# A change to a kernel

A Trainium2 kernel in raw Bass for eight cores. Each change is traced through the code before it is run; then its result is given, and at the end why.

## The inputs

From the reference program:

~~~python
kernel_name = 'mk_hybrid_d1_jaxref_1024_1b0abb'
~~~

The reference program's inputs, by name, type and shape, before any split over the cores:

~~~text
L0_attn_a_x: float32 [8, 2048, 1024]
L0_attn_a_Wq: float32 [1024, 1024]
L0_attn_a_Wk: float32 [1024, 1024]
L0_attn_a_Wv: float32 [1024, 1024]
L0_attn_a_Wo: float32 [1024, 1024]
L0_attn_a_bo: float32 [1024]
L0_attn_a_lambda_q1: float32 [64]
L0_attn_a_lambda_k1: float32 [64]
L0_attn_a_lambda_q2: float32 [64]
L0_attn_a_lambda_k2: float32 [64]
L0_attn_a_delta_gain: float32 [8]
L0_attn_a_cos_head_delta: float32 [8]
L0_attn_a_cos_logit_scale_raw: float32 []
L0_attn_a_subln_weight: float32 [128]
L0_attn_b_W_qkv: float32 [1024, 3072]
L0_attn_b_W_o: float32 [1024, 1024]
L0_ffn_kernel: float32 [1024, 1024]
L0_ffn_bias: float32 [1024]
L0_ffn_a: float32 [1024, 16]
L0_ffn_b: float32 [16, 1024]
~~~

## The kernel

This version passes the check below. Parts that the changes do not touch are left out, as marked.

~~~python
import contextlib
import math
from functools import partial
import numpy as np
import concourse.bass as bass
import concourse.mybir as mybir
from concourse.bass_utils import run_bass_kernel_spmd
F32 = mybir.dt.float32
BF16 = mybir.dt.bfloat16
AX = mybir.AxisListType.X
OP = mybir.AluOpType
AF = mybir.ActivationFunctionType
N_CORES = 8
T = 2048
D = 1024
NCH = 8
QT = 512
NQT = T // QT
HA = 8
HB = 16
LAMBDA_INIT = 0.5
COS_MAX = 15.0
ALPHA = 0.5
RMS_EPS = 1e-5
LN_EPS = 1e-5
COS_EPS = 1e-6
EXPB_SHIFT = -4.0
MAGIC = 12582912.0
QA = 256
NKS = 8
E_RING = 4
G_RING = 3
S_RING = 3
EB_RING = 4
QB_RING = 3
T1_RING = (4, 3)
T2_RING = (2, 1)
VA = 129
VB = 65
NTB = T // 128
BY_POOL = (4, 5)
NUA = NQT * 2 * HA
NSA = NUA * NKS
def ap_of(t, offset, dims):
    return bass.AP(t.tensor if isinstance(t, bass.AP) else t, offset, dims)
def cols_bc(ap, n):
    return bass.AP(ap.tensor, ap.offset, [list(ap.ap[0]), list(ap.ap[1]), [0, n]])
def rows_bc(ap, n):
    return bass.AP(ap.tensor, ap.offset, [list(ap.ap[0]), [0, n], list(ap.ap[1])])
def col_bc(ap, n):
    return bass.AP(ap.tensor, ap.offset, [list(ap.ap[0]), [0, n]])
def every(ap, first, pitch, n):
    return bass.AP(ap.tensor, ap.offset + first, [list(ap.ap[0]), [pitch, n]])
def rows_of(dram, b, n=128):
    return ap_of(dram, b * n * D, [[D, n], [1, D]])
def blocks_of(ap, n):
    return bass.AP(ap.tensor, ap.offset, [list(ap.ap[0]), [128, n], [1, 128]])
def w_cols(dram, c0, n):
    return ap_of(dram, c0, [[D, 128], [128 * D, NCH], [1, n]])
def split(ap, n):
    m = ap.ap[1][1] // n
    return bass.AP(ap.tensor, ap.offset, [list(ap.ap[0]), [m, n], [1, m]])
def flat(ap):
    return bass.AP(ap.tensor, ap.offset, [list(ap.ap[0]), [1, ap.ap[1][1] * ap.ap[2][1]]])
def pair_of(ap):
    return bass.AP(ap.tensor, ap.offset, [list(ap.ap[0]), [VA, 2], [1, 128]])
def ring(n, i):
    return i % n, 16 * (i // n + 1)
# ... lines 69 to 72 left out
    def qk(kind, t, h):
        nonlocal g
        seq.append(("grp", kind, g, t, h, len(norms)))
        late.append(len(norms))
        norms.append((kind, g, t, h))
        g += 1
        if len(late) > 1:
            seq.append(("norm", late.pop(0)))
    def v(t, hf, tb):
        nonlocal g
        seq.append(("grp", "v", g, t, hf, tb))
        while late:
            seq.append(("norm", late.pop(0)))
        seq.append(("vout", g, t, hf, tb))
        g += 1
# ... lines 88 to 94 left out
        two = (2 * pair, 2 * pair + 1)
        todo = [(t, hf, tb) for t in two for hf in range(2) for tb in range(4)]
        def next_v():
            t, hf, tb = todo.pop(0)
            v(t, hf, tb)
            if pair == 0 and hf == 1 and tb == 3:
                seq.extend(("dturn", 8 + 4 * t + i, g - 1) for i in range(4))
            if pair == 1:
                seq.append(("quant",))
# ... lines 104 to 124 left out
class Pace:
    def __init__(self):
        self.gens, self.calls, self.clock, self.credit, self.out = [], [], 0, 0.0, []
        self.n_ln = NTB
        self.group_bank, self.n_lora = [], 0
        self.banks = []
        self.turned, self.kept = set(), set()
        self.ln_at, self.f_at, self.l_at = {}, {}, {}
        self.made = set()
        self.o_at = {}
        self.turn_steps = 1
        self.dve, self.room, self.freed, self.gap = [], 0.0, set(), 1
    def put(self, *label):
        self.out.append(label)
    def later(self, steps, fn):
        self.calls.append((self.clock + steps, fn))
    def vector(self, steps, cost, *label, then=None):
        self.later(steps, lambda: self.dve.append((cost, label, then)))
# ... lines 143 to 164 left out
    def take_bank(self):
        name, before = self.banks.pop(0)
        j = len(self.group_bank)
        self.group_bank.append((name, before))
        self.banks.append((name, j))
        return j
# ... lines 171 to 187 left out
    def put_later(self, steps, *label):
        self.later(steps, lambda: self.put(*label))
    def stats_put(self, b, second, hf):
# ... lines 191 to 194 left out
        self.ln_at[b, second] = i
        self.vector(0, 0.3, "ln_ag", b, i, then=lambda: self.later(1, scale))
        def scale():
            self.put("ln_sc", b, i)
            if self.gap and second != "b2":
                self.later(3, apply)
            else:
                self.vector(4, 1.1, "ln_av", b, i, second, then=applied)
        def apply():
            self.put("ln_ap", b, i, second)
            applied()
        def applied():
            if second == "a3":
                self.keep(b, i)
                if b + 4 < NTB:
                    self.put("xload", b + 4)
            else:
                self.turn_ln(b, i)
    def turn_ln(self, b, i):
        self.put("ln_turn", b, i)
        self.later(self.turn_steps, lambda: self.turned.add((b, i)))
    def ffn(self, b, second, stat):
        stage = second[0]
        while (b, self.ln_at.get((b, second))) not in self.turned:
            yield 0
        j = self.take_bank()
        self.l_at[stage, b] = (self.n_lora, j)
        self.n_lora += 1
        for c in range(NCH):
            self.put("l_mm", b, c, j)
            if c < NCH - 1:
                yield 0.3
        self.vector(1, 0.4, "l_cp", b, j, then=lambda: self.freed.add(j))
        yield -0.3
        while j not in self.freed:
            yield 0
        yield from [0] * self.gap
        for hf in range(2):
# ... lines 233 to 239 left out
            if stat:
                self.vector(2, 1, "f_stat", b, hf, j, then=partial(self.stats_put, b, "a3", hf))
            yield -1
            while j not in self.freed:
                yield 0
            yield from [0] * self.gap
    def added(self, b, hf, j, stat):
        self.freed.add(j)
        if hf and stat:
            self.put_later(1, "x2_st", b)
        elif hf:
            self.put_later(1, "out_st", b)
            if b + 4 < NTB:
                self.put_later(1, "xload", b + 4)
    def after_a(self, n):
        last = n == NTB // 2 - 1
        two = (2 * n, 2 * n + 1)
        if n == 0:
            self.put("xload", 2)
            self.put("xload", 3)
        for b in two:
            yield from self.out_proj(b, True)
        if last:
            self.put("wq_load", len(self.group_bank) - 1)
        if two[1] == 11:
            self.put("wk_load", len(self.group_bank) - 1)
        for b in two:
            yield from self.ffn(b, "a2", True)
    def keep(self, b, i):
        self.put("xn3_st" if b // 4 == 2 else "xs_turn", b, i)
        self.kept.add(b)
    def project(self, groups, first):
        for g in range(first, first + len(groups)):
            for c in range(NCH):
                self.put("p_mm", g, c)
                yield 1
                if c == 2 and g > first + 1:
                    self.close(g - 2, groups, first)
            self.put("p_ev", g)
            if groups[g - first][0] == "v":
                self.made.add(groups[g - first])
        for g in (g - 1, g):
            yield 0
            yield 0
            self.close(g, groups, first)
        yield 0
        for b in range(4):
            self.put("xload", b)
    def close(self, g, groups, first):
        e = groups[g - first]
        self.put("p_end", g)
        self.made.add(e)
        if e == ("k", NQT - 1, HA - 1):
            self.put("wo_load", g)
    def after_b(self, t):
        four = range(4 * t, 4 * t + 4)
        for b in four:
            yield from self.out_proj(b, False)
        for b in four:
            yield from self.ffn(b, "b2", False)
PREP_STEPS = range(-2, 62, 4)
def project_order():
    def heads(kind, t):
        return [(kind, t, h) for h in range(HA)]
    def values(t):
        return [("v", t, hf, tb) for hf in range(2) for tb in range(4)]
    ahead = heads("k", 0) + heads("k", 1) + values(0) + heads("q", 0) + heads("q", 1)
    behind = [e for two in zip(values(1), heads("k", 2)) for e in two] + values(2) + heads("q", 2)
    return ahead, behind + heads("k", 3) + values(3) + heads("q", 3)
PACE_A = ((2, 2), (1, 2))
ROOM_A = (1.0, -0.3, 0.1, 0.6, 1.0, 0.1, 0.1, 0.6)
ROOM_LEAST = 0.2
ANY = 1e9
LAST_PAIR = 8
PACE_B = (4.2, 3, 3, 3.4)
def plan_background(blocks):
    p = Pace()
    work = {}
    def step(key, rate, cap, room=ANY):
        p.out = work.setdefault(key, [])
        p.step(rate, cap, room)
    p.banks = [("pB", None)]
    for s in PREP_STEPS:
        work["a", s] = [("prep",)]
    for s in range(NSA + NKS):
        step(("a", s), *PACE_A[s % 2], ROOM_A[s % NKS])
        u = (s - NKS) // NKS
        if u >= 0 and s % NKS == 6 and u % HA == HA - 1 and u < NUA - 1:
            p.gens.append(p.after_a(u // HA))
    ahead, behind = project_order()
    p.banks.insert(0, ("pBc", "tanh"))
    p.turn_steps = 7
    p.gap = 0
    for g in range(len(ahead)):
        if g == LAST_PAIR:
            p.gens.append(p.after_a(NTB // 2 - 1))
        step(("k", g), 6, 6)
    n = 0
    while p.gens or p.calls or p.dve:
        step(("end_k", n), 1e9, 1e9)
        n += 1
    p.n_groups_a = len(p.group_bank)
    p.gap = 1
    p.credit = 0.0
    p.banks = [("pBb", "proj"), ("pBc", "proj")]
    p.gens = [p.project(behind, len(ahead))]
    p.made.update(ahead)
    nb = len(blocks)
    for s in range(nb + 5):
        if s >= 2 and s - 2 < nb:
            t, c, j = blocks[s - 2]
            if j == 4 * t + 3 and c == HB // 2 - 1:
                p.gens.append(p.after_b(t))
        rate = PACE_B[blocks[min(s, nb - 1) if s >= 0 else 0][0]]
        step(("b", s), rate, rate)
        if s + 2 < nb:
            t, c, j = blocks[s + 2]
            while t and not p.made.issuperset([("q", t, c)] + [("v", t, c // 4, tb) for tb in range(4)]):
                step(("b", s), 8, 8)
    for k in range(4):
        p.banks.insert(0, (f"pS{k}", "exp"))
    n = 0
    while p.gens or p.calls or p.dve:
        step(("end_b", n), 1e9, 1e9)
        n += 1
    return p, work
def build_program():
# ... lines 367 to 370 left out
    def dram_in(name, shape):
        di[name] = nc.dram_tensor(name, list(shape), F32, kind="ExternalInput").ap()
# ... lines 373 to 383 left out
    d_out = nc.dram_tensor("out", [T, D], F32, kind="ExternalOutput").ap()
    d_x2t = nc.dram_tensor("x2", [T, D], F32, kind="Internal").ap()
    d_xn3 = nc.dram_tensor("xn3", [T, D], BF16, kind="Internal").ap()
    d_amax = nc.dram_tensor("amax", [128], F32, kind="Internal").ap()
    def sem(name):
        return base.enter_context(nc.semaphore(name))
    def sems(name, n):
        return [sem(f"{name}{i}") for i in range(n)]
    def sb(name, shape, dtype, stack=None):
        return (stack or base).enter_context(nc.sbuf_tensor(name, list(shape), dtype))
    def ps(name, stack, cols=QT):
        return stack.enter_context(nc.psum_tensor(name, [128, cols], F32))
    K = sb("K", (128, HA, T), BF16)
    V = sb("V", (128, 16, HB * VB), BF16)
    Q = sb("Q", (128, HA, T), BF16)
# ... lines 399 to 410 left out
    am = sb("am", (128, 160), F32)
    st = sb("st", (128, NTB, 18), F32)
    nident = sb("nident", (128, 128), BF16)
    Qn2 = sb("Qn", (128, 4, 128), BF16)
# ... lines 415 to 438 left out
    E = [sb(f"E{i}", (128, 2, 2, QA), BF16, s2a) for i in range(E_RING)]
# ... lines 440 to 461 left out
    pS = [base.enter_context(nc.psum_tensor(f"pS{i}", [128, 2, QT], F32)) for i in range(2)]
# ... lines 463 to 473 left out
    def late_v(first):
        return ap_of(Vf, 8 * HB * VB // 2 + first, [list(Vf.ap[0]), [1, QT]])
    def q_tile(t):
        return Q[:, :, QT * t:QT * (t + 1)]
    EB = [xn[1][:, 2 * i:2 * i + 2, :] for i in range(EB_RING)]
# ... lines 479 to 488 left out
    def t1_of(n, t):
        return split(early[n % 4] if t < 2 else late_ro[n % 3], 2)
    def t2_of(n, t):
        return Kf[:, 4 + 2 * (n % 2):6 + 2 * (n % 2), QT:QT + QT // 2] if t < 2 else split(late_ro[3], 2)
    def heads_of_v(b, pitch, n, h0, nh):
        ap = V[:, b, :]
        return bass.AP(ap.tensor, ap.offset + pitch * h0, [list(ap.ap[0]), [pitch, nh], [1, n]])
    seq1, norms, n_grp1 = order_one()
    blocks = [(t, c, j) for t in range(NQT) for c in range(HB // 2) for j in range(4 * t + 4)]
    NB = len(blocks)
    pace, work = plan_background(blocks)
    ln_at, f_at, l_at, o_at = pace.ln_at, pace.f_at, pace.l_at, pace.o_at
    n_late = {k: sum(1 for key in work if key[0] == k) for k in ("end_k", "end_b")}
    ahead, behind = project_order()
# ... lines 503 to 508 left out
    n_pm = sum(1 for e in ahead if e[0] != "v")
    def turned(g):
        n = qk_no[groups2[g]]
        return pYb[n % 2][:, :] if g < len(ahead) else qp[n % QB_RING][:, :]
    def bank2(g):
        if g < len(ahead):
            return bank_of[f"pS{g % 4}"]
        return (pBb, pBc)[g % 2][:, :]
    def qa_unit(u):
        t, qs, h = u // (2 * HA), u // HA % 2, u % HA
        return h, slice(QT * t + QA * qs, QT * t + QA * (qs + 1))
    def on_pe(s):
        return s % 4 == 1
    def pe_gates(s):
        return (s + 2) // 4
    def q_lo(t, j):
        return max(0, 128 * j - QT * t)
    def ln_rows(second, b):
        if second == "a2":
            return xm[b % 2]
        if second == "a3":
            return xm[2 + b % 2]
        return xb2[b % 4]
# ... lines 532 to 536 left out
    consts, ln_ag, ln_rs, ln_ap = (sem(n) for n in ("consts", "ln_ag", "ln_rs", "ln_ap"))
# ... lines 538 to 547 left out
    g3, qb_a, p_ev, ro_w, ro_po = (sem(n) for n in ("g3", "qb_a", "p_ev", "ro_w", "ro_po"))
    pm3, d_perm, d_cs, d_qp = sem("pm3"), sem("d_perm"), sems("d_cs", 4), sems("d_qp", QB_RING)
    def qp_landed(n):
        return 64 * len(range(n, n_pm - 1, -QB_RING))
    vone, wo_po = sem("vone"), sem("wo_po")
    b_s, b_e, b_m, b_y, b_n, b_yt = (sem(n) for n in ("b_s", "b_e", "b_m", "b_y", "b_n", "b_yt"))
    def x_landed(b, stage):
        return 16 * (b // 4 + 1) + {"one": 0, "a": 64, "b": 128}[stage]
    def tensor_program(pe):
        def wait_turned(t):
            if t < 2:
                pe.wait_ge(t_act, 4 * t + 4)
                pe.wait_ge(t_ve, 4 * t + 4)
            else:
                for i in range(4):
                    pe.wait_ge(d_t1[i], 16 * (t - 1))
# ... lines 564 to 566 left out
        for e in seq1:
            if e[0] == "turn":
                b = e[1]
                pe.wait_ge(ln_ap, b + 1)
                for k in range(2):
                    if b:
# ... lines 573 to 614 left out
            def wait_bank():
                if before == "tanh":
                    pe.wait_ge(s_g, NSA)
                elif before == "exp":
                    pe.wait_ge(b_e, NB)
                elif before == "proj":
                    pe.wait_ge(p_ev, len(groups2))
                elif before is not None:
                    pe.wait_ge(bg_ev, before + 1)
# ... lines 624 to 694 left out
        def step_a(s):
            pe.wait_ge(s_g, s + 1)
            pe.matmul(pL[2 * (s % 2) + 1][:, :], nident[:, :], Gt[s % G_RING][:, :], start=False,
                      stop=True, skip_group_check=True).then_inc(s_a, 1)
        def step_d(s):
            u = s // NKS
            h, _ = qa_unit(u)
            if s:
                pe.wait_ge(s_g, s)
            if s % NKS == 0:
                pe.wait_ge(qn, u + 1)
            for jj in range(2):
                j = 2 * (s % NKS) + jj
                m = pe.matmul(pD[:, QA * jj:QA * (jj + 1)], K[:, h, 128 * j:128 * (j + 1)],
                              Qn[u % 2], start=True, stop=True)
            m.then_inc(s_d, 1)
# ... lines 711 to 752 left out
        def project(g, c0, c1):
            e = groups2[g]
            kind, t = e[0], e[1]
            if c0 == 0:
                if g < 4:
                    pe.wait_ge(s_e, NSA)
                elif g < len(ahead):
                    pe.wait_ge(p_ev, g - 3)
                elif g < len(ahead) + 2:
                    pe.wait_ge(bg_ev, pace.n_groups_a)
                else:
                    pe.wait_ge(p_ev, g - 1)
                if kind == "k":
                    pe.wait_ge(d_w[2 + e[2] // 4], 32)
                elif kind == "q":
                    pe.wait_ge(d_w[e[2] // 4], 32)
                else:
                    pe.wait_ge(d_w[4 + e[2]], 32)
                for i in range(4):
                    if t == 2:
                        pe.wait_ge(d_xs[i], 16)
                    else:
                        pe.wait_ge(d_x3[i], 16 * (t + 1))
            for c in range(c0, c1):
                if kind == "v":
                    lhs, rhs = (xs[t][:, c, 128 * e[3]:128 * (e[3] + 1)],
                                wvb[:, c, 512 * e[2]:512 * (e[2] + 1)])
                elif kind == "k":
                    h = e[2]
                    lhs, rhs = wk2[h // 4][:, c, 128 * (h % 4):128 * (h % 4 + 1)], xs[t][:, c, :]
                else:
                    lhs, rhs = Wo[:, c, 128 * e[2]:128 * (e[2] + 1)], xs[t][:, c, :]
                m = pe.matmul(bank2(g), lhs, rhs, start=c == 0, stop=c == NCH - 1)
            if c1 == NCH:
                m.then_inc(g3, 1)
        def exchange(g):
            e = groups2[g]
            if e[0] == "v":
                return
            n = qk_no[e]
            pe.wait_ge(qb_a, n + 1)
            if n == 0:
                pe.wait_ge(d_perm, 16)
            if n < 2:
                pe.wait_ge(yev, 2 * NUA)
            else:
                pe.wait_ge(ro_w, n - 1)
            pe.matmul(turned(g), perm[:, :], qb[n % QB_RING][:, :], start=True, stop=True).then_inc(pm3, 1)
        for g in range(len(ahead)):
            project(g, 0, NCH)
            if g >= 2:
                exchange(g - 2)
            for label in work.get(("k", g), ()):
                background(label)
        for g in (len(ahead) - 2, len(ahead) - 1):
            exchange(g)
        for i in range(n_late["end_k"]):
            for label in work["end_k", i]:
                background(label)
        def step_bs(s):
            t, c, j = blocks[s]
            q0 = q_lo(t, j)
            js, qsl = slice(128 * j, 128 * (j + 1)), slice(q0, QT)
            if s >= 2:
                pe.wait_ge(b_e, s - 1)
            else:
                pe.wait_ge(p_ev, len(ahead) - 2 + 2 * s)
            if j == 0:
                pe.wait_ge(ro_po, qk_no["q", t, c] + 1)
            pe.matmul(pS[s % 2][:, 0, q0:QT], K[0:64, c, js], Q2[t][0:64, c, qsl], start=True, stop=True,
                      tile_position=(0, 0))
            pe.matmul(pS[s % 2][:, 1, q0:QT], K[64:128, c, js], Q2[t][64:128, c, qsl], start=True,
                      stop=True, tile_position=(64, 0)).then_inc(b_s, 1)
        masked = [0]
        def step_by(s):
            t, c, j = blocks[s]
            i = t * (HB // 2) + c
            e = EB[s % EB_RING]
            pe.wait_ge(b_e, s + 1)
            if 128 * j >= QT * t:
                masked[0] += 1
                pe.wait_ge(b_m, masked[0])
            for b in range(q_lo(t, j) // 128, 4):
                k = b // 2
                if j == 0 and b % 2 == 0 and i:
                    pe.wait_ge(b_n, 2 * (i - 1) + k + 1)
                if j == 4 * t and b == 0 and c % 4 == 0:
                    pe.wait_ge(p_ev, groups2.index(("v", t, c // 4, 3)) + 1)
                for hd in range(2):
                    h = 2 * c + hd
                    c0 = 130 * (b % 2) + VB * hd
                    m = pe.matmul(pYb[k][:, c0:c0 + VB], e[:, hd, 128 * b:128 * (b + 1)],
                                  V[:, j, VB * h:VB * (h + 1)],
                                  start=j == 0 and b % 2 == 0 and hd == 0, stop=j == 4 * t + b,
                                  skip_group_check=True)
            m.then_inc(b_y, 1)
        in_b[0] = 1
        pe.wait_ge(ro_w, qk_no["q", 0, HA - 1] + 1)
        pe.wait_ge(vone, 1)
        for s in range(-2, NB + 5):
            first = s >= 2 and s - 2 < NB and blocks[s - 2][2] == 0
            if 0 <= s - 2 < NB and not first:
                step_by(s - 2)
            for label in work.get(("b", s), ()):
                background(label)
            if 0 <= s + 2 < NB:
                step_bs(s + 2)
            if first:
                step_by(s - 2)
        for i in range(n_late["end_b"]):
            for label in work["end_b", i]:
                background(label)
    def vector_program(ve):
        own = [0]
        def mark(inst):
            inst.then_inc(v_own, 1)
            own[0] += 1
        ve.memset(bass.AP(Vb.tensor, Vb.offset + 128, [list(Vb.ap[0]), [HB * VB, 16], [VA, HA]]), 1.0)
        ve.memset(lneps, LN_EPS)
        ve.memset(lntiny, 1e-30)
        ve.memset(mhalf, -0.5)
        ve.memset(shiftb, EXPB_SHIFT)
        ve.memset(mone, -1.0).then_inc(consts, 1)
        def ln_stats(b, hf):
            mark(ve.bn_stats(st[:, b, 6 * hf:6 * hf + 6], x[:, b % 4, 512 * hf:512 * (hf + 1)]))
        def ln_aggr(b):
            ve.wait_ge(v_own, own[0])
            ve.bn_aggr(st[:, b, 12:14], st[:, b, 0:12]).then_inc(ln_ag, 1)
        def quantize():
# ... lines 882 to 908 left out
            ve.wait_ge(v_own, own[0])
            mark(ve.scalar_tensor_tensor(rowsc[:, :], scaled, qscale[:, 1:2], unscaled, OP.mult, OP.add))
            for hf in (1, 0):
                if hf == 0:
# ... lines 913 to 915 left out
                for i in range(4):
                    mark(ve.tensor_scalar(x[:, i, :], x[:, i, :], qscale[:, 1:2], MAGIC, OP.mult, OP.add))
                    yield
                    ve.wait_ge(v_own, own[0])
# ... lines 920 to 938 left out
        def scalars_second():
            ve.wait_ge(sc_a, 1)
            mark(ve.scalar_tensor_tensor(lam[:, :], sc[:, 290:291], LAMBDA_INIT, sc[:, 291:292], OP.add,
                                         OP.subtract))
            mark(ve.tensor_scalar(sc[:, 310:311], sc[:, 308:309], 1.0, None, OP.add))
            mark(ve.tensor_scalar(sc[:, 312:320], sc[:, 300:308], ALPHA, 1.0, OP.mult, OP.add))
            ve.wait_ge(v_own, own[0])
            mark(ve.reciprocal(sc[:, 311:312], sc[:, 310:311]))
# ... lines 947 to 953 left out
        for e in seq1:
# ... lines 955 to 960 left out
            elif e[0] == "apply":
# ... lines 962 to 965 left out
                if b - 1 in BY_POOL:
                    ve.wait_ge(ln_ap, b)
                if b >= 8:
                    ve.wait_ge(t_act, b - 7)
                    ve.wait_ge(t_ve, b - 7)
                ve.tensor_scalar(wq[:, b % 8, :], x[:, b % 4, :], st[:, b, 12:13], st[:, b, 14:15],
                                 OP.subtract, OP.mult).then_inc(ln_ap, 1)
            elif e[0] == "turn":
                b = e[1]
# ... lines 975 to 993 left out
        def prepare():
            for _ in range(13):
                yield
            ve.wait_ge(d_fk, 96)
            mark(ve.tensor_scalar(xm[0], x[:, 0, :], rowsc[:, :], low, OP.mult, OP.mult))
            yield
            ve.wait_ge(v_own, own[0])
            ve.scalar_tensor_tensor(fbb[:, :], x[:, 0, :], rowsc[:, :], xm[0], OP.mult,
                                    OP.subtract).then_inc(rows_v, 1)
            yield
        prep = prepare()
        def background(label):
            kind = label[0]
            if kind == "prep":
                next(prep, None)
            elif kind == "p_ev":
                project(label[1])
            elif kind == "p_end":
                turn_sines(label[1])
            elif kind in ("o_add", "o_stat", "l_cp", "f_add", "f_stat"):
                b, j = label[1], label[-1]
                bank = bank_of[pace.group_bank[j][0]]
                stage = "b" if in_b[0] else "a"
                if kind in ("o_add", "f_add"):
                    cols = slice(512 * label[2], 512 * (label[2] + 1))
                    ve.wait_ge(bg_mm, j + 1)
                    if kind == "o_add":
                        if label[2] == 0:
                            ve.wait_ge(d_x[b % 4], x_landed(b, stage))
                        ve.tensor_tensor(x[:, b % 4, cols], bank, x[:, b % 4, cols],
                                         OP.add).then_inc(bg_ev, 1)
                    else:
                        ve.scalar_tensor_tensor(x[:, b % 4, cols], bank, qscale[:, 0:1],
                                                x[:, b % 4, cols], OP.mult, OP.add).then_inc(bg_ev, 1)
                elif kind == "l_cp":
                    k, _ = l_at[stage, b]
                    ve.wait_ge(bg_mm, j + 1)
                    ve.tensor_copy(lora[k % 2][0:16, :], bank[0:16, 0:128]).then_inc(bg_ev, 1)
                else:
                    ve.wait_ge(bg_ev, j + 1)
                    ln_stats(b, label[2])
            elif kind == "ln_ag":
                ln_aggr(label[1])
            elif kind == "ln_av":
                _, b, i, second = label
                ve.wait_ge(ln_rs, i + 1)
                if second == "a2":
                    ve.wait_ge(d_xt[(b - 2) % 4], 16 * ((b - 2) // 4 + 1))
                elif second == "a3":
                    ve.wait_ge(d_x3[(b - 2) % 4], 16 * ((b - 2) // 4 + 1))
                elif b >= 4:
                    ve.wait_ge(d_xb[b % 4], 16 * (b // 4))
                else:
                    ve.wait_ge(g3, len(groups2))
                ve.tensor_scalar(ln_rows(second, b), x[:, b % 4, :], st[:, b, 12:13], st[:, b, 15:16],
                                 OP.subtract, OP.mult).then_inc(ln_ap, 1)
        def step_s(s):
            ve.wait_ge(s_l, s + 1)
            ve.wait_ge(s_g, s + 1)
            if s >= S_RING:
                ve.wait_ge(s_e, s - S_RING + 1)
            sx, gt = Sx[s % S_RING], Gt[s % G_RING]
            m = ve.tensor_tensor(sx[:, 0, :], pL[2 * (s % 2)][:, :], gt[:, :], OP.add)
            if not on_pe(s):
                m = ve.tensor_tensor(sx[:, 1, :], pL[2 * (s % 2) + 1][:, :], gt[:, :], OP.subtract)
            m.then_inc(s_s, 1)
        def y_out(u, sg):
            if sg == 0:
                ve.wait_ge(s_y, NKS * (u + 1))
                if u >= 2:
                    ve.wait_ge(yt_po, u - 1)
            ve.tensor_copy(Yt[u % 2][:, sg, :], pY[sg][:, 0:2 * VA]).then_inc(yev, 1)
        def y_rms(u):
            ve.wait_ge(zz_po, u + 1)
            ve.reduce_sum(cu[u % 2][:, 6:8], zz[:, :, :], AX).then_inc(rms_v, 1)
# ... lines 1069 to 1081 left out
        def project(g):
            e = groups2[g]
            t = e[1]
            if e[0] == "v":
                ve.wait_ge(g3, g + 1)
                if t == 2 and e[2:] == (0, 0):
                    ve.wait_ge(vone, 2)
                ve.tensor_copy(heads_of_v(4 * t + e[3], VB, 64, 8 * e[2], 8),
                               split(bank2(g), 8)).then_inc(p_ev, 1)
                return
            n = qk_no[e]
            ve.wait_ge(qb_a, n + 1)
            ring_t1 = T1_RING[t // 2]
            if n >= ring_t1:
                ve.wait_ge(ro_po, n - ring_t1 + 1)
            if t >= 2:
                for i in (2, 3):
                    ve.wait_ge(d_x2[i], 64)
            ve.wait_ge(d_cs[t], 32)
            ve.tensor_tensor(t1_of(n, t), split(bank2(g), 2), split(cosb[t], 2), OP.mult).then_inc(p_ev, 1)
        def turn_sines(g):
            e = groups2[g]
            t = e[1]
            if e[0] == "v":
                return
            n = qk_no[e]
            if g < len(ahead):
                ve.wait_ge(pm3, n + 1)
            else:
                ve.wait_ge(d_qp[n % QB_RING], qp_landed(n))
            ring_t2 = T2_RING[t // 2]
            if n >= ring_t2:
                ve.wait_ge(ro_po, n - ring_t2 + 1)
            ve.tensor_tensor(t2_of(n, t), split(turned(g), 2), split(sinb[t], 2), OP.mult).then_inc(ro_w, 1)
        ve.wait_ge(s_y, NSA)
        for g in range(len(ahead)):
            project(g)
            if g >= 2:
                turn_sines(g - 2)
            for label in work.get(("k", g), ()):
                background(label)
        for g in (len(ahead) - 2, len(ahead) - 1):
            turn_sines(g)
        for i in range(n_late["end_k"]):
            for label in work["end_k", i]:
                background(label)
        in_b[0] = 1
        ve.wait_ge(d_tri, 16)
        def mask(s):
            t, c, j = blocks[s]
            q0 = q_lo(t, j)
            e = EB[s % EB_RING]
            ve.wait_ge(b_e, s + 1)
            ve.tensor_tensor(e[:, :, q0:q0 + 128], e[:, :, q0:q0 + 128], rows_bc(tri[:, :], 2),
                             OP.mult).then_inc(b_m, 1)
        def norm_b(i, s):
            ve.wait_ge(b_y, s + 1)
            if i >= 3:
                ve.wait_ge(d_yb[(i - 3) % 4], 16 * ((i - 3) // 4 + 1))
            for k in range(2):
                y = pYb[k][:, 0:4 * VB]
                mark(ve.reciprocal(rb[i % 2][:, 4 * k:4 * k + 4], every(y, 64, VB, 4)))
                ve.wait_ge(v_own, own[0])
                ve.tensor_tensor(split(flat(ytb[i % 3][:, 2 * k:2 * k + 2, :]), 4),
                                 bass.AP(y.tensor, y.offset, [list(y.ap[0]), [VB, 4], [1, 64]]),
                                 cols_bc(rb[i % 2][:, 4 * k:4 * k + 4], 64), OP.mult).then_inc(b_n, 1)
# ... lines 1148 to 1159 left out
    def scalar_program(ac):
# ... lines 1161 to 1221 left out
        def project(g):
            e = groups2[g]
            if e[0] == "v":
                return
            n = qk_no[e]
            ac.wait_ge(g3, g + 1)
            if n >= QB_RING:
                if n - QB_RING < n_pm:
                    ac.wait_ge(pm3, n - QB_RING + 1)
                else:
                    ac.wait_ge(d_qp[n % QB_RING], qp_landed(n - QB_RING))
            ac.activation(qb[n % QB_RING][:, :], bank2(g), AF.Copy).then_inc(qb_a, 1)
        ac.wait_ge(s_y, NSA)
        for g in range(len(ahead)):
            project(g)
        for label in work.get(("b", -2), ()) + work.get(("b", -1), ()):
# ... lines 1238 to 1252 left out
    def gpsimd_program(po):
        own = [0]
        def done(inst):
            inst.then_inc(p_own, 1)
            own[0] += 1
            po.wait_ge(p_own, own[0])
        po.dma_start(out=blk[:, :], in_=di["blk"]).then_inc(d_c, 16)
        po.dma_start(out=ident[:, :], in_=di["ident"]).then_inc(d_c, 16)
        def load_w(i, hf):
            n = ("WqT", "WkT", "WvT")[i]
            po.dma_start(out=W3[i][:, :, 512 * hf:512 * (hf + 1)],
                         in_=w_cols(di[n], 512 * hf, 512)).then_inc(d_w[2 * i + hf], 16)
        po.wait_ge(consts, 1)
        for e in seq1:
# ... lines 1267 to 1277 left out
            elif e[0] == "apply" and e[1] in BY_POOL:
                b = e[1]
                po.wait_ge(ln_rs, b + 1)
                po.wait_ge(ln_ap, b)
                po.tensor_scalar(wq[:, b % 8, :], x[:, b % 4, :], st[:, b, 12:13], st[:, b, 14:15],
                                 OP.subtract, OP.mult).then_inc(ln_ap, 1)
            if e[0] == "stats":
                b = e[1]
# ... lines 1286 to 1289 left out
        def make_qn(u):
            h, qsl = qa_unit(u)
            if u >= 2:
                po.wait_ge(s_d, NKS * (u - 1))
            po.tensor_tensor(Qn[u % 2], Q[:, h, qsl], col_bc(gs[:, h:h + 1], QA),
                             OP.mult).then_inc(qn, 1)
# ... lines 1296 to 1310 left out
        def y_rms(u):
            c = cu[u % 2]
            po.wait_ge(rms_v, u + 1)
            done(po.tensor_tensor(c[:, 6:8], c[:, 6:8], c[:, 4:6], OP.add))
            done(po.tensor_tensor(c[:, 8:10], c[:, 6:8], col_bc(mhalf, 2), OP.pow))
            if u >= 3:
                k, v = ring(4, u - 3)
                po.wait_ge(d_yn[k], v)
            po.tensor_tensor(yt[u % 3][:, :, :], z[:, :, :], cols_bc(c[:, 8:10], 128),
                             OP.mult).then_inc(yt_po, 1)
        def clip(n):
            hf, i = (1, 0)[n // 4], n % 4
            po.wait_ge(qz_v, n + 1)
            po.wait_ge(d_t1[i], 16 * (hf + 1))
            po.tensor_scalar(wq[:, 4 * hf + i, :], x[:, i, :], -8.0, None, OP.max).then_inc(qz, 1)
        def prepare():
            yield
            for hf in range(2):
                if hf:
                    yield
                    yield
                po.wait_ge(d_fk, 64 + 16 * hf)
                for i in range(4):
                    po.tensor_scalar(Wo[:, 4 * hf + i, :], x[:, i, :], wsc, None,
                                     OP.mult).then_inc(wo_v, 1)
                    yield
        prep = prepare()
        def background(label):
            kind = label[0]
            if kind == "prep":
                next(prep, None)
            elif kind == "ln_sc":
                _, b, i = label
                po.wait_ge(ln_ag, i + 1)
                done(po.tensor_scalar(st[:, b, 14:15], st[:, b, 13:14], LN_EPS, None, OP.add))
                po.tensor_tensor(st[:, b, 15:16], st[:, b, 14:15], mhalf, OP.pow).then_inc(ln_rs, 1)
            elif kind == "ln_ap":
                _, b, i, second = label
                po.wait_ge(ln_rs, i + 1)
                if second == "a2":
                    if b < 2:
                        po.wait_ge(rows_v, 1)
                    else:
                        po.wait_ge(d_xt[(b - 2) % 4], 16 * ((b - 2) // 4 + 1))
                elif b < 2:
                    po.wait_ge(rows_v, 1)
                else:
                    po.wait_ge(d_x3[(b - 2) % 4], 16 * ((b - 2) // 4 + 1))
                po.tensor_scalar(ln_rows(second, b), x[:, b % 4, :], st[:, b, 12:13], st[:, b, 15:16],
                                 OP.subtract, OP.mult).then_inc(ln_ap, 1)
            elif kind == "wk_load":
                po.wait_ge(bg_mm, label[1] + 1)
                po.dma_start(out=q_tile(2), in_=w_cols(di["WkB"], 512, 512)).then_inc(d_w[3], 16)
            elif kind == "wo_load":
                po.wait_ge(g3, k3_last + 1)
                for hf in range(2):
                    po.dma_start(out=wo2[hf], in_=w_cols(di["WoB"], 512 * hf, 512)).then_inc(d_wo, 16)
            elif kind == "p_end":
                add(label[1])
            elif kind == "wq_load":
                po.wait_ge(bg_mm, label[1] + 1)
                for hf in range(2):
                    po.dma_start(out=Wo[:, :, 512 * hf:512 * (hf + 1)],
                                 in_=w_cols(di["WqB"], 512 * hf, 512)).then_inc(d_w[hf], 16)
# ... lines 1375 to 1386 left out
        for s in range(-3, NSA + NKS):
# ... lines 1388 to 1404 left out
            if s >= 0 and k == 5 and s // NKS + 2 < NUA:
                make_qn(s // NKS + 2)
        def add(g):
            e = groups2[g]
            if e[0] == "v":
                return
            kind, t, h = e
            n = qk_no[e]
            if e == ("q", 0, 0):
                for i in range(4):
                    po.wait_ge(d_yn[i], 16 * (NUA // 4))
                po.dma_start(out=tri[:, :], in_=di["tri"]).then_inc(d_tri, 16)
            po.wait_ge(ro_w, n + 1)
            dst = K[:, h, QT * t:QT * (t + 1)] if kind == "k" else Q2[t][:, h, :]
            po.tensor_tensor(split(dst, 2), t1_of(n, t), t2_of(n, t), OP.add).then_inc(ro_po, 1)
            if e == ("q", 1, HA - 1):
                po.wait_ge(ro_po, n + 1)
                po.memset(every(Vb, 8 * HB * VB + 64, VB, 8 * HB), 1.0).then_inc(vone, 1)
        for g in range(len(ahead)):
            if g >= 2:
                add(g - 2)
            for label in work.get(("k", g), ()):
                background(label)
        for g in (len(ahead) - 2, len(ahead) - 1):
            add(g)
        for i in range(n_late["end_k"]):
            for label in work["end_k", i]:
                background(label)
        in_b[0] = 1
        for s in range(-2, NB + 5):
            for label in work.get(("b", s), ()):
                background(label)
        for i in range(n_late["end_b"]):
            for label in work["end_b", i]:
                background(label)
    def sync_program(sy):
        def load_x(dram, b):
            sy.dma_start(out=x[:, b % 4, :], in_=rows_of(dram, b)).then_inc(d_x[b % 4], 16)
        for b in range(4):
            load_x(di["xN"], b)
        sy.dma_start(out=sc[:, 0:265], in_=di["small"]).then_inc(d_sc, 16)
        sy.dma_start(out=gsw[:, :], in_=di["gainw"]).then_inc(d_sc, 16)
        def load_fker(hf):
            sy.dma_start(out=x[:, :, :], in_=ap_of(di["fker"], 4 * hf * 128 * D,
                                                   [[D, 128], [128 * D, 4], [1, D]])).then_inc(d_fk, 16)
        def quantize():
            sy.wait_ge(ln_ap, NTB)
            load_fker(0)
            for _ in range(9):
# ... lines 1454 to 1466 left out
        for e in seq1:
            if e[0] == "apply" and e[1] + 4 < NTB:
                sy.wait_ge(ln_ap, e[1] + 1)
                if e[1] < 4:
                    sy.wait_ge(d_w[e[1] // 2], 16)
                load_x(di["xN"], e[1] + 4)
            elif e[0] == "dturn":
                _, b, g = e
                t, tb = b // 4, b % 4
                k, v = ring(4, b - 8)
                sy.wait_ge(ln_ap, b + 1)
                sy.wait_ge(grp, g + 1)
                if v > 16:
# ... lines 1480 to 1503 left out
        def background(label):
            kind, b = label[0], label[1] if len(label) > 1 else None
            if kind == "prep":
                next(prep, None)
            elif kind == "xload":
                if in_b[0]:
                    if b >= 4:
                        sy.wait_ge(d_out_s[b % 4], 16 * (b // 4))
                    else:
                        sy.wait_ge(ro_po, n_qk)
                        sy.wait_ge(d_x2[b], 64)
                    load_x(d_x2t, b)
                else:
                    if b >= 4:
                        sy.wait_ge(ln_ap, ln_at[b - 4, "a3"] + 1)
                        sy.wait_ge(d_x2[b % 4], 16 * (b // 4))
                    load_x(di["xN"], b)
            elif kind == "ln_turn":
                i = label[2]
                stage = "b" if in_b[0] else "a"
                turns = d_xb if in_b[0] else d_xt
                sy.wait_ge(ln_ap, i + 1)
                if b >= 4:
                    sy.wait_ge(bg_mm, f_at[stage, b - 4, 1] + 1)
                    sy.wait_ge(turns[b % 4], 16 * (b // 4))
                src = ln_rows("b2" if in_b[0] else "a2", b)
                sy.dma_start(out=xnT[:, :, 128 * (b % 4):128 * (b % 4 + 1)], in_=src,
                             transpose=True).then_inc(turns[b % 4], 16)
            elif kind == "x2_st":
                sy.wait_ge(bg_ev, f_at["a", b, 1] + 1)
                if b >= 4:
                    sy.wait_ge(d_x2[b % 4], 16 * (b // 4))
                sy.dma_start(out=rows_of(d_x2t, b), in_=x[:, b % 4, :]).then_inc(d_x2[b % 4], 16)
            elif kind == "xs_turn":
                sy.wait_ge(ln_ap, label[2] + 1)
                sy.wait_ge(bg_mm, o_at[b] + 1)
                sy.wait_ge(bg_mm, f_at["a", b, 1] + 1)
                if b >= 4:
                    sy.wait_ge(d_x3[b % 4], 16 * (b // 4))
                sy.dma_start(out=xs[b // 4][:, :, 128 * (b % 4):128 * (b % 4 + 1)], in_=ln_rows("a3", b),
                             transpose=True).then_inc(d_x3[b % 4], 16)
                sy.wait_ge(d_x2[b % 4], 16 * (b // 4 + 1))
            elif kind == "p_ev":
                swap(label[1])
            elif kind == "xn3_st":
                sy.wait_ge(ln_ap, label[2] + 1)
                if b >= 4:
                    sy.wait_ge(d_x3[b % 4], 16 * (b // 4))
                sy.dma_start(out=rows_of(d_xn3, b), in_=ln_rows("a3", b)).then_inc(d_x3[b % 4], 16)
                sy.wait_ge(d_x2[b % 4], 16 * (b // 4 + 1))
            elif kind == "out_st":
                sy.wait_ge(bg_ev, f_at["b", b, 1] + 1)
                if b >= 4:
                    sy.wait_ge(d_out_s[b % 4], 16 * (b // 4))
                sy.dma_start(out=rows_of(d_out, b), in_=x[:, b % 4, :]).then_inc(d_out_s[b % 4], 16)
        def load_rope(t):
            for dst, name in ((cosb[t], "cosb"), (sinb[t], "sinbs")):
                sy.dma_start(out=dst, in_=ap_of(di[name], QT * t, [[T, 128], [1, QT]])).then_inc(d_cs[t], 16)
        for s in range(-3, NSA + NKS):
            u, k = (s - NKS) // NKS, s % NKS
            if s == NSA:
                sy.wait_ge(s_y, NSA)
                load_rope(0)
                load_rope(1)
            for label in work.get(("a", s), ()):
                background(label)
            if u >= 0 and k == 6:
# ... lines 1571 to 1576 left out
                sy.dma_start(out=blocks_of(Q[:, h, qsl], 2),
                             in_=ap_of(y, y.offset, [list(y.ap[0]), [1, QA]]),
                             transpose=True).then_inc(d_yn[i], 16)
        def load_xs(i):
            sy.wait_ge(d_x3[i], 48)
            sy.dma_start(out=xs[2][:, :, 128 * i:128 * (i + 1)], in_=rows_of(d_xn3, 8 + i),
                         transpose=True).then_inc(d_xs[i], 16)
        def swap(g):
            e = groups2[g]
            if e[0] == "v":
                return
            n = qk_no[e]
            k = n % QB_RING
            sy.wait_ge(qb_a, n + 1)
            if n - QB_RING >= n_pm:
                sy.wait_ge(ro_w, n - QB_RING + 1)
            for r in range(0, 128, 32):
                sy.dma_start(out=qp[k][r:r + 32, :], in_=qb[k][r ^ 32:(r ^ 32) + 32, :]).then_inc(d_qp[k], 16)
        for g in range(len(ahead)):
            if g in (17, 19, 21, 23):
                load_xs((g - 17) // 2)
            for label in work.get(("k", g), ()):
                background(label)
        for i in range(n_late["end_k"]):
            for label in work["end_k", i]:
                background(label)
        for t in (2, 3):
            sy.wait_ge(ln_ap, ln_at[10 + t, "a3"] + 1)
            sy.wait_ge(d_x2[t - 2], 64)
            load_rope(t)
        in_b[0] = 1
        for s in range(-2, NB + 5):
            if 0 <= s - 2 < NB:
                t, c, j = blocks[s - 2]
                if j == 4 * t + 3:
                    i = t * (HB // 2) + c
                    k, v = ring(4, i)
                    sy.wait_ge(b_n, 2 * i + 2)
                    if v > 16:
                        sy.wait_ge(d_yb[k], v - 16)
                    sy.dma_start(out=blocks_of(Q2[t][:, c, :], 4),
                                 in_=flat(ytb[i % 3][:, :, :]), transpose=True).then_inc(d_yb[k], 16)
            for label in work.get(("b", s), ()):
                background(label)
        for i in range(n_late["end_b"]):
            for label in work["end_b", i]:
                background(label)
        for i in range(4):
# ... lines 1625 to 1633 left out
def _host_prep(inputs):
    f = np.float32
    def rows(w):
        return np.ascontiguousarray(w.reshape(NCH, 128, D))
# ... lines 1638 to 1644 left out
    com["small"] = np.ascontiguousarray(np.tile(np.concatenate(small), (128, 1)))
    gain = np.tile(np.asarray(inputs["L0_attn_a_delta_gain"], f), (128, 1))
# ... lines 1647 to 1666 left out
    com["cosb"] = np.ascontiguousarray(np.tile(cos_, (4, 1)))
    sin_block = np.concatenate([-sin_, sin_], axis=0)
    com["sinbs"] = np.ascontiguousarray(np.tile(sin_block, (2, 1)))
# ... lines 1670 to 1682 left out
def kernel(**inputs):
    in_maps = _host_prep(inputs)
    nc = build_program()
    res = run_bass_kernel_spmd(nc, in_maps, core_ids=list(range(N_CORES)))
    outs = []
    for i in range(N_CORES):
        o = np.asarray(res.results[i]["out"])
        outs.append(o.reshape(T, D))
    return np.ascontiguousarray(np.stack(outs)).astype(np.float32)
~~~

## The check

Each version is built for the chip and then run in the instruction-level simulator with its race detector on. The run must end, and the outputs must be finite and agree with the reference within bounds. A version can fail by a data race, a semaphore race, a deadlock, NaN or inf, wrong values, a read of memory that it has not written, or a refusal by the build. The simulator fills memory that was never written with NaN and refuses most reads of bytes that still belong to an earlier tile. The race detector takes semaphore waits and drains, with what follows from them, as order. Queue order serves between TensorE's matmuls and transposes, except in the row-tile case below; on another engine it does not order a compute instruction's write after an earlier compute instruction's read, whatever the distance. It also counts as data races, when nothing orders them, two engines on one PSUM bank and 32-partition quadrant, reads included; two matmuls from different row tiles of one tiling mode into one bank and quadrant; and two Pool instructions in which different Q7 cores both read or both write the same 16 partitions, the cores being counted from each operand's start partition. A wait on an engine's compute instruction covers its earlier compute instructions. Most reads of SBUF or PSUM bytes last written under another tensor's name are refused, padding included.

## Change 1, to the kernel above

~~~diff
--- before.py
+++ after.py
@@ -303,15 +303,15 @@
         return [(kind, t, h) for h in range(HA)]
     def values(t):
         return [("v", t, hf, tb) for hf in range(2) for tb in range(4)]
-    ahead = heads("k", 0) + heads("k", 1) + values(0) + heads("q", 0) + heads("q", 1)
-    behind = [e for two in zip(values(1), heads("k", 2)) for e in two] + values(2) + heads("q", 2)
+    ahead = heads("k", 0) + heads("k", 1) + values(0) + values(1) + heads("q", 0) + heads("q", 1)
+    behind = [e for two in zip(heads("k", 2), values(2)) for e in two] + heads("q", 2)
     return ahead, behind + heads("k", 3) + values(3) + heads("q", 3)
 PACE_A = ((2, 2), (1, 2))
 ROOM_A = (1.0, -0.3, 0.1, 0.6, 1.0, 0.1, 0.1, 0.6)
 ROOM_LEAST = 0.2
 ANY = 1e9
 LAST_PAIR = 8
-PACE_B = (4.2, 3, 3, 3.4)
+PACE_B = (3.4, 2.8, 2.8, 3.3)
 def plan_background(blocks):
     p = Pace()
     work = {}
@@ -328,7 +328,7 @@
             p.gens.append(p.after_a(u // HA))
     ahead, behind = project_order()
     p.banks.insert(0, ("pBc", "tanh"))
-    p.turn_steps = 7
+    p.turn_steps = 12
     p.gap = 0
     for g in range(len(ahead)):
         if g == LAST_PAIR:
@@ -345,7 +345,7 @@
     p.gens = [p.project(behind, len(ahead))]
     p.made.update(ahead)
     nb = len(blocks)
-    for s in range(nb + 5):
+    for s in range(-2, nb + 5):
         if s >= 2 and s - 2 < nb:
             t, c, j = blocks[s - 2]
             if j == 4 * t + 3 and c == HB // 2 - 1:
@@ -804,8 +804,6 @@
                 exchange(g - 2)
             for label in work.get(("k", g), ()):
                 background(label)
-        for g in (len(ahead) - 2, len(ahead) - 1):
-            exchange(g)
         for i in range(n_late["end_k"]):
             for label in work["end_k", i]:
                 background(label)
@@ -829,6 +827,8 @@
             i = t * (HB // 2) + c
             e = EB[s % EB_RING]
             pe.wait_ge(b_e, s + 1)
+            if s == 0:
+                pe.wait_ge(ro_w, n_pm)
             if 128 * j >= QT * t:
                 masked[0] += 1
                 pe.wait_ge(b_m, masked[0])
@@ -855,6 +855,8 @@
                 step_by(s - 2)
             for label in work.get(("b", s), ()):
                 background(label)
+            if s in (-1, 0):
+                exchange(len(ahead) - 1 + s)
             if 0 <= s + 2 < NB:
                 step_bs(s + 2)
             if first:
@@ -1097,6 +1099,7 @@
             if t >= 2:
                 for i in (2, 3):
                     ve.wait_ge(d_x2[i], 64)
+                ve.wait_ge(ln_ap, ln_at[NTB - 1, "a3"] + 1)
             ve.wait_ge(d_cs[t], 32)
             ve.tensor_tensor(t1_of(n, t), split(bank2(g), 2), split(cosb[t], 2), OP.mult).then_inc(p_ev, 1)
         def turn_sines(g):
@@ -1120,11 +1123,11 @@
                 turn_sines(g - 2)
             for label in work.get(("k", g), ()):
                 background(label)
+        for i in range(n_late["end_k"]):
+            for label in work["end_k", i]:
+                background(label)
         for g in (len(ahead) - 2, len(ahead) - 1):
             turn_sines(g)
-        for i in range(n_late["end_k"]):
-            for label in work["end_k", i]:
-                background(label)
         in_b[0] = 1
         ve.wait_ge(d_tri, 16)
         def mask(s):
@@ -1425,11 +1428,11 @@
                 add(g - 2)
             for label in work.get(("k", g), ()):
                 background(label)
+        for i in range(n_late["end_k"]):
+            for label in work["end_k", i]:
+                background(label)
         for g in (len(ahead) - 2, len(ahead) - 1):
             add(g)
-        for i in range(n_late["end_k"]):
-            for label in work["end_k", i]:
-                background(label)
         in_b[0] = 1
         for s in range(-2, NB + 5):
             for label in work.get(("b", s), ()):
@@ -1592,18 +1595,20 @@
                 sy.wait_ge(ro_w, n - QB_RING + 1)
             for r in range(0, 128, 32):
                 sy.dma_start(out=qp[k][r:r + 32, :], in_=qb[k][r ^ 32:(r ^ 32) + 32, :]).then_inc(d_qp[k], 16)
-        for g in range(len(ahead)):
-            if g in (17, 19, 21, 23):
-                load_xs((g - 17) // 2)
-            for label in work.get(("k", g), ()):
-                background(label)
-        for i in range(n_late["end_k"]):
-            for label in work["end_k", i]:
-                background(label)
-        for t in (2, 3):
+        def load_rope_late(t):
             sy.wait_ge(ln_ap, ln_at[10 + t, "a3"] + 1)
             sy.wait_ge(d_x2[t - 2], 64)
             load_rope(t)
+        for g in range(len(ahead)):
+            if g in (33, 35, 37, 39):
+                load_xs((g - 33) // 2)
+            if g in (41, 43):
+                load_rope_late((g - 37) // 2)
+            for label in work.get(("k", g), ()):
+                background(label)
+        for i in range(n_late["end_k"]):
+            for label in work["end_k", i]:
+                background(label)
         in_b[0] = 1
         for s in range(-2, NB + 5):
             if 0 <= s - 2 < NB:
~~~

### Trace

1. Hunks in order.
 - `project_order`: v1 moves from `behind` to `ahead`, and `behind` zips k2 with v2. This touches every group index, PSUM bank choice and `p_ev`/`g3` value.
 - `PACE_B` is lowered and `turn_steps` goes from 7 to 12, which changes label placement. The plan of phase b starts at s = -2.
 - TensorE: the last two `exchange` calls move to s = -1 and 0. `step_by(0)` gains a `ro_w` wait.
 - VectorE: a `ln_ap` wait is added for t >= 2. `end_k` precedes the last two `turn_sines`.
 - Pool: `end_k` precedes the last two `add`.
 - Sync: `load_xs` moves to g = 33..39 and the late rope loads to g = 41 and 43.

2. Indices. `ahead` is k0 0-7, k1 8-15, v0 16-23, v1 24-31, q0 32-39, q1 40-47, so its length is 48 (it was 40). `behind` is k2/v2 alternating over 48-63, q2 64-71, k3 72-79, v3 80-87, q3 88-95. The q and k order is unchanged, so n is k0 0.., q1 24-31, k2 32-39, and `n_pm` stays 32. Both 40 and 48 are 0 modulo 4, so the phase boundary meets the same banks. `step_bs(0)` takes pS banks 0 and 1, last held by g = 44 and 45, and waits `p_ev` >= 46. `step_bs(1)` waits 48. Each `p_ev` by VectorE follows `qb_a`, so ScalarE has read the bank too.

3. Is v1 too early? Group 24 reads `xs[1]` after `d_x3[i]` >= 32, which blocks 4-7 supply. It writes V tiles 4-7 after `ve.wait_ge(s_y, NSA)`, the same gate under which v0 writes tiles 0-3. The first increment of `vone` is in lines left out. The 64-column copy at pitch 65 skips the ones column, so the two do not overlap. `step_by` at t=1, j=4 waits `p_ev` 28 or 32, which matches indices 27 and 31.

4. v2 now comes at g = 49, right after the boundary. Do tiles 8-15 still hold scratch? `late_v` views them. VectorE waits `vone` 2, set by the Pool memset after `ro_po` 32. `add(47)` waited `ro_w` 32, which is `turn_sines(47)` complete and so every earlier VectorE read and, through `pm3`, TensorE's `exchange(47)`. Any rope table or product there that the first 32 turns use is finished.

5. The moved exchanges. `exchange(46)` has n=30 and waits `qb_a` 31 and `ro_w` 29; `exchange(47)` waits 32 and 30. `ro_w` 30 is `turn_sines(45)`, run in VectorE's loop at g = 47. ScalarE's `qb` for n=31 waits `pm3` 29, i.e. `exchange(44)`, made in the loop at g = 46. These results go to `pYb[0]` and `pYb[1]`. The first `step_by` writing `pYb` is at s=2 and waits `ro_w` 32, so VectorE has read both. `step_bs` in between writes pS, different banks.

6. Can TensorE block before `exchange(47)`? VectorE handles no phase-b label before `turn_sines(47)`, so nothing earlier in TensorE may need `p_ev` 49. `project(50)` does (`p_ev` >= g-1), but groups 48 and 49 take 16 units and the plan gives about 3.4 x 3 = 10 by s=0. Groups 48 and 49 wait `bg_ev` >= `n_groups_a`, which VectorE supplies in `end_k`, now before `turn_sines`. `step_bs(2)` comes after `exchange(47)`. No cycle closes.

7. VectorE's and Pool's new order at the end. `turn_sines(46)` needs `ro_po` 29 and `turn_sines(47)` needs 30; `add(44)` and `add(45)` are in Pool's loop at g = 46 and 47, before `end_k`. `project(47)` needs `ro_po` 28, `add(43)` at 45. The printed `end_k` handlers need neither of the moved calls.

8. Plan from s=-2: `blocks[min(s, nb - 1) if s >= 0 else 0]` already covers negative s, and `blocks[s + 2]` starts at 0. The loops of TensorE, Pool and Sync start at -2. ScalarE adds `work.get(("b", -2), ())` to the -1 entry: both are now lists, so the sum is legal. VectorE's phase-b loop is left out; the first p_ev falls near s = -1 or 0, and its start is not guessed at.

9. Late rope loads: (41-37)//2 = 2 and (43-37)//2 = 3. They wait for the a3 LN of blocks 12 and 13 and `d_x2[0]`, `d_x2[1]` >= 64, the old guards. Are those labels ahead of g=41 on Sync? Pair 6 is started at u=55, s = 8+440+6 = 454, with over 60 steps of phase a and then 41 groups at rate 6. It should be finished, though `step` is left out.

10. The old position also came after every `xs_turn` of `end_k`, so `d_cs[2]` implied that the a3 LN of block 15 had read its row. That is lost. The late products' guards `d_x2[2]`, `d_x2[3]` cover only the stores. The new `ve.wait_ge(ln_ap, ln_at[NTB - 1, "a3"] + 1)` restores the LN part, and VectorE's own `end_k` precedes the call, so it can be met. Block 14's LN has a lower number. The t2 write follows the same wait on VectorE.

11. `load_xs`: (33-33)//2 .. (39-33)//2 give 0..3. Each still waits `d_x3[i]` 48; the reader at g=48 waits `d_xs[i]` 16. Moving a load later behind the same guard removes no earlier wait. Where `xs[2]` lies is left out.

12. `turn_steps` 12 delays `ffn` of blocks 14 and 15; leftovers fall to `end_k`. The q weights are read at g=32 instead of 24; `wq_load` comes after `out_proj` and before `ffn`, and the pair starts at g=8 as before. That gives 24 groups of room instead of 16.

13. Phase b rates. t=2 starts at block 96 and needs q2 h0 at g=64, 17 groups or 136 units; 32x3.4 + 64x2.8 = 288 are available. The `while t` loop forces any shortage. Scratch in K's t=2 columns: `turn_sines(32)` waits `ro_po` 32 (ring 1), and `add(48)` waits `ro_w` 33, so all earlier reads precede the overwrite. For q2 h7, g=71, t1 needs n-3, closed at c=2 of g-1, before its `p_ev`. Swap for n=32 waits `qb_a` 33, and ScalarE's write there waited `pm3` 30.

14. Weighing. No fault follows from the printed lines. The riskiest new accesses are `step_by(0)` over `pYb`, closed by `pe.wait_ge(ro_w, n_pm)`, and the late t1 write over LN rows, closed by the new `ln_ap` wait. What remains are hidden overlays and VectorE's hidden loop. The forecast is a pass.

Verdict before the run: it passes the check (chance of passing: 82 in 100).

### Result

The version passed the check. It also gave the right result on a Trainium2 chip.

## Why change 1 passed

A near version failed with a data race:

~~~text
RaceCondition: Single-core race (core 0)
WRITE(x) without proper synchronization with prior op READ(x) which is DVE instruction #1568, but this WRITE is only synchronized with DVE instructions through #1567.
Prior Instruction I-21168 : DVE TensorScalarPtr out=[dt.bfloat16@xn1_set+3072:[[4096, 128], [1, 1024]]] in=[dt.float32@x_set+3072:[[4096, 128], [1, 1024]], dt.float32@st_set+282:[[288, 128], [1, 1]], dt.float32@st_set+285:[[288, 128], [1, 1]]] op0=AluOpType.subtract reverse0=False op1=AluOpType.mult reverse1=False apply_transpose=False is_tensor_scalar_addr=False is_scalar_tensor_tensor=False is_tensor_tensor_scan=False negate_second_output=False  update:S[ln_ap]++1
[cut]
~~~

From that version to this one:

~~~diff
--- before.py
+++ after.py
@@ -1100,4 +1100,5 @@
                 for i in (2, 3):
                     ve.wait_ge(d_x2[i], 64)
+                ve.wait_ge(ln_ap, ln_at[NTB - 1, "a3"] + 1)
             ve.wait_ge(d_cs[t], 32)
             ve.tensor_tensor(t1_of(n, t), split(bank2(g), 2), split(cosb[t], 2), OP.mult).then_inc(p_ev, 1)
~~~

The easiest place to break is the first late rope product (t = 2), written by VectorE through `t1_of`. In the passing kernel Sync ran `load_rope(2)` only after `end_k`, where `xs_turn` waits on `ln_ap` for the last a3 normalisations. VectorE's `ve.wait_ge(d_cs[t], 32)` therefore also implied that block 15's LN had finished reading its row. The change issues that load at g = 41, waiting only on block 12's LN and on `d_x2[0]`, and `d_x2[2]` and `d_x2[3]` cover stores only.

The new `ve.wait_ge(ln_ap, ln_at[NTB - 1, "a3"] + 1)` puts the order back. VectorE runs its `end_k` before the first such product, so the wait can be met.

The near version differs by that line alone. Its message names the unprotected read: `x_set+3072` is row 3 of `x`, and st offset 282 = 15 x 18 + 12 is block 15, in the `ln_av` form that increments `ln_ap`. The write is covered through #1567, one short of #1568. The writer is cut off; likely it is VectorE's t1 product, since a VectorE wait cured it.

The check's rule decides: queue order on VectorE does not order a write after an earlier read. Whether the near version would go wrong on a chip is not run.

The trace in hindsight. The forecast was right. Step 10 decided it: it found that the moved rope load drops the implied order on block 15's LN, and that the new `ln_ap` wait restores it.

Step 13 is false in "`turn_sines(32)` waits `ro_po` 32 (ring 1)": group 32 is q0 h0, n = 16, ring 2, which waits `ro_po` 15; the wait described belongs to `turn_sines(48)`, n = 32. Step 2's "Each `p_ev` by VectorE follows `qb_a`" is false for v groups, which wait `g3` and no `qb_a`; groups 44 to 47 are q groups. Step 1's "This touches every group index" is too wide: groups 0 to 23 and 63 to 95 keep their indices and banks, and only 24 to 62 change.

Steps 3, 8, 9 and 11 rested partly on left-out lines. The pass settles, for the simulator, the doubts over hidden overlays and VectorE's phase-b loop; the chip gave the right result too.

To carry over. When a DMA is issued earlier, list what its completion implied through the waits that ran ahead of it, and check that every later writer of a reused buffer still waits for the last read, even a read on its own VectorE queue.
